# A change to a kernel

A Trainium2 kernel in raw Bass. Each change is traced through the code before it is run; then its result is given, and at the end why.

## The inputs

The reference program's inputs, by name, type and shape:

~~~text
x: float32 [16, 128, 256]
ctx_1024: float32 [16, 128, 256]
mask_1x1xSxS2_if1: int32 [1, 1, 128, 128]
mask_BxSxS2_fk0: float32 [16, 128, 128]
g_xattn: float32 [2]
g_ffn: float32 [2]
L0_xattn_Wq: float32 [256, 256]
L0_xattn_bq: float32 [256]
L0_xattn_Wk: float32 [256, 256]
L0_xattn_bk: float32 [256]
L0_xattn_Wv: float32 [256, 256]
L0_xattn_bv: float32 [256]
L0_xattn_Wo: float32 [256, 256]
L0_xattn_bo: float32 [256]
L0_ffn_Wg: float32 [8, 256, 256]
L0_ffn_Wu: float32 [8, 256, 256]
L0_ffn_Wd: float32 [8, 256, 256]
L0_ffn_Wr: float32 [256, 8]
L0_ffn_temperature: float32 [1]
L1_xattn_Wq: float32 [256, 256]
L1_xattn_bq: float32 [256]
L1_xattn_Wk: float32 [256, 256]
L1_xattn_bk: float32 [256]
L1_xattn_Wv: float32 [256, 256]
L1_xattn_bv: float32 [256]
L1_ffn_wg: float32 [256, 8]
L1_ffn_w1: float32 [8, 256, 1024]
L1_ffn_w2: float32 [8, 1024, 256]
~~~

## The kernel

This version passes the check below. Parts that the changes do not touch are left out, as marked.

~~~python
import math
from contextlib import ExitStack
import numpy as np
import concourse.bass as bass
from concourse import mybir
ALU = mybir.AluOpType
ACT = mybir.ActivationFunctionType
AX = mybir.AxisListType
F32 = mybir.dt.float32
F32R = mybir.dt.float32r
BF16 = mybir.dt.bfloat16
I32 = mybir.dt.int32
P = 128
B, S, D = 16, 128, 256
K2 = D // P
H, DH = 16, 16
T = B * S
GB = 4
G = B // GB
GT = GB * S
UNITS = 2 * B
E = 8
# ... lines 23 to 26 left out
NH = B // 2
PARTS = 4
# ... lines 29 to 31 left out
ROW = D + 4
# ... lines 33 to 40 left out
C_ID, C_TRI, C_ODD, C_IDX, C_REV, C_TOK, C_OWN, C_END = 0, 128, 256, 257, 257 + 128, 257 + 256, 257 + 272, 257 + 288
# ... lines 42 to 56 left out
        self.sem, self.per = sem, per
# ... lines 58 to 68 left out
        self.last = 0
# ... lines 70 to 73 left out
def block_kernel(nc, x, ctxT, maskf, mask0, gx, gf, wa0, bcols, bv0, bo0, w0, wrs, temp, wa1, bv1,
                 w1, w2, const, out, slots, kept):
    with ExitStack() as ctx:
        def sem(name):
            return ctx.enter_context(nc.semaphore(name))
        def sb(name, cols, dt=F32):
            return ctx.enter_context(nc.sbuf_tensor(name, [P, cols], dt))
        psum = ctx.enter_context(nc.psum_tensor("psum", [P, 8, 512], F32))
        ps = psum
        MX, ST, TL, GA, UP, DN = 0, 2, 4, 5, 6, 7
        x_all = sb("x_all", B * ROW).rearrange("p (t c) -> p t c", c=ROW)
        cst = sb("cst", C_N)
        ident = cst[:, C_ID:C_ID + P]
        neg_ident = sb("neg_ident", P)
        parity = sb("parity", 2)
        ones_r = sb("ones_r", P, F32R)
# ... lines 90 to 98 left out
        wr_raw = sb("wr_raw", 2 * K2 * E).rearrange("p (l k n) -> p l k n", l=2, k=K2)
# ... lines 100 to 122 left out
        wr = [w.rearrange("p (l k n) -> p l k n", l=2, k=K2) for w in pair(2 * K2 * P)]
# ... lines 124 to 142 left out
        def fcut(cols):
            wat[0] += cols
            assert wat[0] <= WORK, wat
            return work[:, wat[0] - cols:wat[0]]
# ... lines 147 to 185 left out
        p1T = fcut(GT).rearrange("p (b q) -> p b q", b=GB)
        lg1T = fcut(GT)
# ... lines 188 to 194 stand in the diff
        xn_a = [fcut(D) for _ in range(GB)]
        stB = fcut(6 * GB).rearrange("p (n s) -> p n s", s=6)
# ... lines 197 to 202 left out
        raw4 = [fcut(4096).rearrange("p (a n) -> p a n", a=2) for _ in range(2)]
        xd = [fcut(D) for _ in range(2)]
# ... lines 205 to 209 left out
        def reciprocal_root(dve, step, var, r, t):
            step(dve.tensor_scalar(t, var, EPS, None, ALU.add))
            step(dve.tensor_scalar(r.bitcast(I32), t.bitcast(I32), -0.5, float(0x5f3759df), ALU.mult, ALU.add))
            for _ in range(3):
                step(dve.tensor_tensor(u := scratch[:, 0:r.shape[1]], r, r, ALU.mult))
                step(dve.scalar_tensor_tensor(u, u, -0.5, t, ALU.mult, ALU.mult))
                step(dve.scalar_tensor_tensor(r, u, 1.5, r, ALU.add, ALU.mult))
        def alone(eng):
            eng.sem_inc(s_passed, 1)
        s_mask0 = sem("mask0_loaded")
        s_const, s_small, s_bias = sem("const_loaded"), sem("small_loaded"), sem("column_biases_loaded")
# ... lines 221 to 223 left out
        s_setup = Steps(sem("vector_setup_step"), 0)
        s_wa_hi, s_wa_lo = sem("attn_weights_high"), sem("attn_weights_low")
# ... lines 226 to 231 stand in the diff
        k_hi, k_lo, k_m = sem("k_high"), sem("k_low"), sem("k_masked")
        v_ok = sem("v_ready")
# ... lines 234 to 253 left out
        def signal(name, per):
            sg[name] = Signal(sem(name), per)
# ... lines 256 to 268 stand in the diff
        s1, s1m, m1 = sem("scores1_ready"), sem("scores1_masked"), sem("max1_ready")
        e1 = sem("probs1_ready")
        t1, p1_ok = sem("probs1_transposed"), sem("probs1T_ready")
        a1 = sem("attn1_ready")
        x3 = sem("x3_ready")
        l1, l1c, l1t = sem("logits1_ready"), sem("logits1_copied"), sem("logits1_transposed")
        ex1, r1e = sem("gate_shift_ready"), sem("gate_exp_ready")
        oh1, loc1, dest = sem("onehot_ready"), sem("places_ready"), sem("rows_ready")
        s_xs = [sem(f"{n}_slots_loaded") for n in ("first", "second", "other")]
        s_raw4 = [sem(f"expert1_weights_loaded{i}") for i in range(2)]
        w4_hi, w4_l1, w4_l2 = signal("expert1_high", 4), signal("expert1_w1_low", 2), signal("expert1_w2_low", 2)
# ... lines 280 to 305 left out
        def routed_at(b):
            return b // GB - 1 if b % GB == 0 and 0 < b // GB <= G else None
        def norm_at(b):
            if routed_at(b) is not None:
                h = b // 2 + 2
            elif b % 2 and routed_at(b - 1) is None:
# ... lines 312 to 315 left out
        def runs(n):
            return 0 <= n < NF
# ... lines 318 to 324 stand in the diff
                sp.dma_start(c_half[h % 2], ctxT[:, h * HT:(h + 1) * HT].rearrange("(k p) t -> p k t", p=P)
                             ).then_inc(s_c[h % 2], 16)
            def weights(m):
                sp.dma_start(wa0_raw[:, m, :, :], wa0[m].rearrange("(k p) n -> p k n", p=P)).then_inc(s_waraw[m], 16)
            def x_load(i, a, z):
                sp.dma_start(x_all[:, a:z, 0:D], x[a:z].rearrange("b s d -> s b d")).then_inc(s_x[i], 16)
# ... lines 331 to 344 left out
            for i, b in enumerate((bv0, bo0, bv1)):
                sp.dma_start(biasr[:, i * D:(i + 1) * D], b.rearrange("(a d) -> a d", a=1).to_broadcast([P, D])
                             ).then_inc(s_small, 16)
            sp.dma_start(wr_raw, wrs.rearrange("l (k p) e -> p l k e", p=P)).then_inc(s_small, 16)
            for a, i, n in ((gx, 0, 2), (gf, 2, 2), (temp, 4, 1)):
                sp.dma_start(scal[:, i:i + n], a.rearrange("(a d) -> a d", a=1).to_broadcast([P, n])
                             ).then_inc(s_small, 16)
# ... lines 352 to 386 left out
            def base_out(g):
                sp.wait_ge(x3, GB * g + GB)
# ... lines 389 to 451 left out
        def _(act):
# ... lines 453 to 524 left out
            def normalise_a(g):
                act.wait_ge(sa, g + 1)
                if g:
                    act.wait_ge(nat, GB * g)
                else:
                    act.wait_ge(x1t, B)
                for t in range(g * GB, (g + 1) * GB):
                    act.activation(xn_a[t % GB], x_all[:, t, 0:D], ACT.Identity, bias=shiftA[:, t:t + 1], scale=rstdA[:, t:t + 1]
                                   ).then_inc(na, 1)
            def ctx3_high(g):
                act.wait_ge(s_c3, g * 16 + 16)
                if g:
                    act.wait_ge(pk3, 2 * g)
                    act.wait_ge(pv3, 2 * g)
                act.activation(cT[0], c_in, ACT.Copy).then_inc(c3_hi, 1)
# ... lines 540 to 576 left out
            def logits_copy(g):
# ... lines 578 to 580 left out
                act.activation(lgT[0:E, :], ps[0:E, MX, :], ACT.Copy).then_inc(lgc, 1)
            for b in range(GB, STEPS):
                fa, fb = experts_of(b)
                nxt = (b + 1) // 2 + 1
                ahead, group, chosen = nxt < NH, routed_at(b), routed_at(b - 1)
# ... lines 586 to 630 left out
                if group is not None:
                    sigmoid_exp(group)
            w4_hi.credit(act)
            def split(g, i, a):
                act.wait_ge(s_raw4[i], 32 * g + 32)
                if not isinstance(g, int) or (g, i) != (0, 0):
                    act.wait_ge(d4.sem, d4.before(g, i + 1))
                act.activation(w4[i][0][:, a, :], raw4[i][:, a, :], ACT.Copy).then_inc(w4_hi.sem, 1)
            def xa_high(g):
                for c in range(2):
                    act.wait_ge(nat, GB * g + 2 * c + 2)
# ... lines 642 to 654 stand in the diff
                    if g:
                        act.wait_ge(a1, 2 * g)
                    act.activation(v1[:, 2 * c:2 * c + 2, :], ps[:, 2 + c, :].rearrange("p (b n) -> p b n", b=2), ACT.Copy
                                   ).then_inc(v1_ok, 1)
            def k1_evict(g):
                for m in range(2):
                    act.wait_ge(pk3, 2 * g + m + 1)
                    if g:
                        act.wait_ge(s1, g)
                    act.activation(k1[:, m, :], ps[:, m, :], ACT.Identity, bias=biasc[:, 6 + m:7 + m]).then_inc(k1_ok, 1)
            def q1_evict(g):
                for m in range(2):
                    act.wait_ge(pq3, 2 * g + m + 1)
                    act.activation(q1[:, m, :], ps[:, m, :], ACT.Identity, bias=bq1s[:, m:m + 1], scale=1.0 / 16
                                   ).then_inc(q1_ok, 1)
            def exponentials1(g):
                act.wait_ge(m1, g + 1)
                if g:
                    act.wait_ge(x3, GB * g)
                for b in range(GB):
                    act.activation(sc1[:, b, :], sc1[:, b, :], ACT.Exp, bias=nmax[:, b:b + 1], accum_out=sum1[:, b:b + 1]
                                   ).then_inc(e1, 1)
            def probs_copy(g):
                act.wait_ge(t1, g + 1)
                if g:
                    act.wait_ge(a1, 2 * g)
                act.activation(p1T, ps[:, 4, :].rearrange("p (b q) -> p b q", b=GB), ACT.Copy).then_inc(p1_ok, 1)
            def xb_high(g):
                for c in range(2):
                    act.wait_ge(nbt, GB * g + 2 * c + 2)
                    if g:
                        act.wait_ge(l1, g)
                    act.activation(two_seqs(xnT_b[0], c), in_bank(mix_banks(g) + c), ACT.Copy).then_inc(nb_hi, 1)
            def logits1_copy(g):
                act.wait_ge(l1, g + 1)
                if g:
                    act.wait_ge(l1t, g)
                act.activation(lg1T[0:E, :], ps[0:E, gate_bank(g), :], ACT.Copy).then_inc(l1c, 1)
            def gate_exp(g):
                act.wait_ge(ex1, g + 1)
                act.activation(r3[3], r3[2], ACT.Exp).then_inc(r1e, 1)
# ... lines 696 to 713 left out
            exponentials1(0)
            silu(28, 0)
            xa_high(1)
            h_high(28, 0)
            probs_copy(0)
            silu(28, 1)
            ctx3_high(1)
            h_high(28, 1)
            silu(29, 0)
            h_high(29, 0)
# ... lines 724 to 730 stand in the diff
            silu(30, 1)
            logits1_copy(0)
            h_high(30, 1)
            k1_evict(1)
            silu(31, 0)
            gate_exp(0)
            h_high(31, 0)
            q1_evict(1)
            silu(31, 1)
            normalise_a(2)
# ... lines 741 to 775 stand in the diff
                act.wait_ge(xd_t.sem, xd_t.now(g, i + 1))
                act.wait_ge(h1.sem, h1.before(g, 8 * i + 8))
# ... lines 778 to 790 left out
            def turn(g, last):
                for i in range(2):
                    nxt = (g, 1) if i == 0 else (g + 1, 0)
                    more = i == 0 or not last
# ... lines 795 to 809 left out
        def _(dve):
            su = s_setup
            def step(ins):
                dve.wait_ge(vs.sem, vs.done(ins))
            def weights_low(n):
                m = ORDER0[n]
                dve.wait_ge(s_wa_hi, n + 1)
                dve.tensor_tensor(wa[1][:, m, :, :], wa0_raw[:, m, :, :], wa[0][:, m, :, :], ALU.subtract).then_inc(s_wa_lo, 1)
# ... lines 818 to 840 left out
            def small_ready():
# ... lines 842 to 845 left out
                dve.wait_ge(su.sem, su.last)
# ... lines 847 to 849 left out
            def moments0(h):
# ... lines 851 to 853 left out
                dve.wait_ge(vs.sem, vs.last)
# ... lines 855 to 908 left out
            def o_low(b):
                dve.wait_ge(oT_hi, b + 1)
                dve.tensor_tensor(oT[1], front(TL), oT[0], ALU.subtract).then_inc(oT_lo, 1)
# ... lines 912 to 914 left out
            def add_residual(b):
# ... lines 916 to 918 left out
                dve.scalar_tensor_tensor(xo, ps[:, TL, 256:512], tgate[:, 0:1], xo, ALU.mult, ALU.add).then_inc(x1, 1)
# ... lines 920 to 934 left out
            def x1_low(b):
                dve.wait_ge(x1_hi, b + 1)
                sel = slice(b % GB * P, (b % GB + 1) * P)
                dve.tensor_tensor(xnF[b // GB % 2][1][:, :, sel], front(x1_bank(b)), xnF[b // GB % 2][0][:, :, sel],
                                  ALU.subtract).then_inc(x1_lo, 1)
# ... lines 940 to 944 left out
            def h_low(n, m):
                i = 2 * n + m
                dve.wait_ge(hh, i + 1)
                dve.tensor_tensor(hT[n % 2][1][:, m, :], gu[i % 2], hT[n % 2][0][:, m, :], ALU.subtract).then_inc(hl, 1)
            def accumulate(n, half):
# ... lines 950 to 955 left out
                for j in range(2):
                    t = 2 * half + j
                    ins = dve.scalar_tensor_tensor(x_all[:, g * GB + t, 0:D], ps[:, DN, j * D:(j + 1) * D],
# ... lines 959 to 965 left out
            def over_e(col):
                return col.rearrange("p (t o) -> p t o", o=1).to_broadcast([P, GB, E])
# ... lines 968 to 975 left out
            def routing_z(g):
                dve.wait_ge(lgt, g + 1)
# ... lines 978 to 983 stand in the diff
                seq(dve.scalar_tensor_tensor(rt[6], rt[1], 0.0, rt[6], ALU.is_le, ALU.mult))
                dve.wait_ge(r_inh, g + 1)
                seq(dve.tensor_scalar(rt[2], rt[2], 1.0, None, ALU.add))
                seq(dve.reciprocal(rt[2], rt[2]))
                seq(dve.tensor_scalar(rt[2], rt[2], -GOLD, None, ALU.add))
                dve.scalar_tensor_tensor(rt[3], rt[2], -1.0, rt[2], ALU.mult, ALU.max).then_inc(r_dist, 1)
            def zones(g):
                dve.wait_ge(r_in, g + 1)
                seq(dve.tensor_tensor(rt[4], rt[4], rt[6], ALU.mult))
                seq(dve.tensor_reduce(rs[0], r[4], AX.X, ALU.add))
# ... lines 994 to 1010 left out
            def stats_a(g, col):
                dve.wait_ge(ac, 2 * E * (g + 1))
                for b in range(GB):
                    vs.done(dve.bn_stats(stA[:, col + b, :], x_all[:, g * GB + b, 0:D]))
            def moments_a(g, col):
                dve.wait_ge(vs.sem, vs.last)
                for b in range(GB):
                    vs.done(dve.bn_aggr(mvA[:, g * GB + b, :], stA[:, col + b, :]))
                dve.wait_ge(vs.sem, vs.last)
            def root_a(first, groups):
                sel = slice(first * GB, (first + groups) * GB)
                reciprocal_root(dve, step, mvA[:, sel, 1:2].rearrange("p n o -> p (n o)"), rstdA[:, sel],
                                newtonA[:, 0:groups * GB])
                dve.scalar_tensor_tensor(shiftA[:, sel], mvA[:, sel, 0:1].rearrange("p n o -> p (n o)"), -1.0, rstdA[:, sel],
                                         ALU.mult, ALU.mult).then_inc(sa, groups)
# ... lines 1026 to 1036 left out
            dve.wait_ge(su.sem, su.last)
# ... lines 1038 to 1042 left out
            dve.wait_ge(s_small, 16 * 7)
# ... lines 1044 to 1073 left out
            for b in range(GB, STEPS):
                fa, fb = experts_of(b)
                nxt = (b + 1) // 2 + 1
                ahead, group, chosen = nxt < NH, routed_at(b), routed_at(b - 1)
# ... lines 1078 to 1140 left out
                    else:
                        q_low(nxt, TL)
                if runs(fb):
# ... lines 1144 to 1149 stand in the diff
                    else:
                        v_add(nxt, TL)
                if runs(fb):
                    h_low(fb, 1)
                if group is not None:
                    distance(group)
                if runs(fb - 1):
                    accumulate(fb - 1, 1)
            def xa_low(g):
                for c in range(2):
                    dve.wait_ge(na_hi, 2 * g + c + 1)
                    dve.tensor_tensor(two_seqs(xnT[1], c), in_bank(2 + c), two_seqs(xnT[0], c), ALU.subtract
                                      ).then_inc(na_lo, 1)
            def mask_and_max(g):
# ... lines 1164 to 1174 left out
            def attention_gates(g):
                dve.wait_ge(e1, GB * g + GB)
                step(dve.reciprocal(gsc, sum1))
                step(dve.tensor_scalar(gsc, gsc, tgate[:, 1:2], None, ALU.mult))
            def add_attention(g):
                for b in range(GB):
                    dve.wait_ge(a1, 2 * g + b // 2 + 1)
                    dve.wait_ge(xv, g * GB + b + 1)
                    xo = x_all[:, g * GB + b, 0:D]
                    dve.scalar_tensor_tensor(xo, ps[:, mix_banks(g) + b // 2, (b % 2) * D:(b % 2 + 1) * D], gsc[:, b:b + 1],
                                             xo, ALU.mult, ALU.add).then_inc(x3, 1)
            def moments_b(g):
                dve.wait_ge(x3, GB * g + GB)
                for b in range(GB):
                    vs.done(dve.bn_stats(stB[:, b, :], x_all[:, g * GB + b, 0:D]))
                dve.wait_ge(vs.sem, vs.last)
                for b in range(GB):
                    vs.done(dve.bn_aggr(mvB[:, b, :], stB[:, b, :]))
                dve.wait_ge(vs.sem, vs.last)
            def root_b(g):
                sel = slice(g * GB, (g + 1) * GB)
                r = x_all[:, sel, D:D + 1].rearrange("p n o -> p (n o)")
                reciprocal_root(dve, step, mvB[:, :, 1:2].rearrange("p n o -> p (n o)"), r, newtonB)
                dve.scalar_tensor_tensor(x_all[:, sel, D + 1:D + 2], mvB[:, :, 0:1], -1.0, x_all[:, sel, D:D + 1],
                                         ALU.mult, ALU.mult).then_inc(sb_ok, 1)
            def xb_low(g):
                for c in range(2):
                    dve.wait_ge(nb_hi, 2 * g + c + 1)
                    dve.tensor_tensor(two_seqs(xnT_b[1], c), in_bank(mix_banks(g) + c), two_seqs(xnT_b[0], c), ALU.subtract
                                      ).then_inc(nb_lo, 1)
            top, rank, gate, row, place = (r3s[i] for i in range(5))
            def over8(col):
                return col.rearrange("p (t o) -> p t o", o=1).to_broadcast([P, GB, E])
            def pick_expert(g):
                lp = ps[:, gate_bank(g), 0:GB * E].rearrange("p (b e) -> p b e", e=E)
                dve.wait_ge(l1t, g + 1)
                step(dve.tensor_reduce(top, lp, AX.X, ALU.max))
                step(dve.tensor_tensor(r3[0], lp, over8(top), ALU.is_equal))
                step(dve.tensor_tensor(r3[0], r3[0], cst[:, C_REV:C_REV + GB * E].rearrange("p (b e) -> p b e", e=E), ALU.mult))
# ... lines 1214 to 1222 stand in the diff
                dve.wait_ge(r1e, g + 1)
                step(dve.tensor_reduce(gate, r3[3], AX.X, ALU.add))
                step(dve.reciprocal(gate, gate))
                step(dve.tensor_scalar(x_all[:, g * GB:(g + 1) * GB, D + 2:D + 3], gate.rearrange("p (b o) -> p b o", o=1),
                                       tgate[:, 3:4], None, ALU.mult))
            def pick_place(g):
                dve.wait_ge(loc1, g + 1)
                step(dve.tensor_tensor(r3[1], ps[:, gate_bank(g), GB * E:2 * GB * E].rearrange("p (b e) -> p b e", e=E),
                                       oh_b[:, :, :], ALU.mult))
                step(dve.tensor_reduce(place, r3[1], AX.X, ALU.add))
                step(dve.tensor_tensor(row, row, place, ALU.add))
                step(dve.scalar_tensor_tensor(row, place, float(CAP), row, ALU.is_lt, ALU.mult))
                dve.tensor_tensor(tok_idx[:, g * GB:(g + 1) * GB], row, cst[:, C_OWN + g * GB:C_OWN + (g + 1) * GB], ALU.add
                                  ).then_inc(dest, 1)
# ... lines 1237 to 1293 left out
            slot_and_gate(0)
            h_mult(31, 1)
            pick_place(0)
# ... lines 1297 to 1299 left out
            accumulate(31, 1)
            mask_and_max(1)
# ... lines 1302 to 1335 stand in the diff
                                      ).then_inc(xd_ok.sem, 1)
            def slots_low(g, i):
                dve.wait_ge(di_hi.sem, di_hi.now(g, i + 1))
                dve.tensor_tensor(slot_cols(diT[i][1]), in_bank(6 + i), slot_cols(diT[i][0]), ALU.subtract
                                  ).then_inc(di_lo.sem, 1)
            def split_w2(g, i):
                dve.wait_ge(w4_hi.sem, w4_hi.now(g, 2 * i + 2))
                dve.tensor_tensor(w4[i][1][:, 1, :], raw4[i][:, 1, :], w4[i][0][:, 1, :], ALU.subtract).then_inc(w4_l2.sem, 1)
            def hidden_low(g, i, f):
                dve.wait_ge(h1_hi.sem, h1_hi.now(g, 8 * i + f + 1))
                dve.scalar_tensor_tensor(h4[i][1][:, f, :], ps[:, f % 4, 0:CAP], 0.0, h4[i][0][:, f, :], ALU.max, ALU.subtract
                                         ).then_inc(h1_lo.sem, 1)
            def rows_out(g, i, last):
# ... lines 1349 to 1356 left out
                for j in range(2):
# ... lines 1358 to 1360 left out
                    ins = dve.scalar_tensor_tensor(yo[i][j], ps[:, 4 if last and j else 4 + i, j * D:(j + 1) * D], row[:, D + 2:D + 3],
                                                   row[:, 0:D], ALU.mult, ALU.add)
                    ins.then_inc(y4.sem if j else ds4.sem, 1)
            def turn(g, last):
                for i in range(2):
                    nxt = (g, 1) if i == 0 else (g + 1, 0)
                    more = i == 0 or not last
                    for f in range(8):
                        hidden_low(g, i, f)
                    if more:
                        slots_low(*nxt)
                        split_w2(*nxt)
                    rows_out(g, i, last and i == 1)
# ... lines 1374 to 1379 stand in the diff
        @block.tensor
        def _(pe):
            THREE = ((0, 0), (0, 1), (1, 0))
            def product(dst, left, right, last_of=None):
                n = 0
                for k in range(K2):
                    for i, j in THREE:
                        mm = pe.matmul(dst, left(i, k), right(j, k), start=(n == 0), stop=(n == 3 * K2 - 1))
                        n += 1
                return mm
# ... lines 1390 to 1395 left out
            def v_project(h, bank):
                pe.wait_ge(c_lo, h + 1)
                for s in range(2):
                    mm = product(ps[:, bank, s * D:(s + 1) * D], lambda i, k: cH[h % 2][i][:, k, s * P:(s + 1) * P],
                                 lambda j, k: wa[j][:, 2, k, :])
                mm.then_inc(pj_v, 1)
            def xn_transpose(h, bank):
                pe.wait_ge(ln0, 2 * h + 2)
                for s in range(2):
                    for k in range(K2):
                        mm = pe.transpose(ps[:, bank, s * 256 + k * P:s * 256 + (k + 1) * P], xn0[s][:, k * P:(k + 1) * P], ident)
                mm.then_inc(xt_tr, 1)
# ... lines 1408 to 1412 left out
            def hide_for_max(u):
                if u:
# ... lines 1415 to 1420 stand in the diff
            def hide_shifted(u):
                if u:
                    pe.wait_ge(ex, u)
                for j in range(2):
                    pe.matmul(ps[:, ST + j, :], ident_b[:, :], hide[:, 1:2, :].to_broadcast([P, 4, P]), start=True, stop=False,
                              skip_group_check=True)
            def scores_for_max(u):
# ... lines 1428 to 1432 left out
                for m in range(2):
                    for j in range(2):
                        r = 32 * (2 * gp + j)
                        mm = pe.matmul(ps[:, MX + j, m * 256:(m + 1) * 256], qT[h % 2][r:r + 32, m, t:t + P],
                                       kM[h % 2][r:r + 32, m, :, t:t + P], start=False, stop=True, skip_group_check=True)
                mm.then_inc(sc_q, 1)
# ... lines 1439 to 1451 left out
            def shift(u):
                pe.wait_ge(dg, u + 1)
                for j in range(2):
                    mm = pe.matmul(ps[:, ST + j, :], ones_r[:, :], diag[:, 4 * j:4 * j + 4, :],
                                   start=False, stop=True, skip_group_check=True)
                mm.then_inc(sc_k, 1)
# ... lines 1458 to 1465 left out
            def values(b):
# ... lines 1467 to 1477 left out
                for gp in range(2):
                    for j in range(2):
                        c = 2 * gp + j
                        for s in range(4):
                            head = (s // 2) * 8 + c * 2 + s % 2
                            mm = pe.matmul(ps[32 * s:32 * s + 32, TL, c * P:(c + 1) * P], v0[h % 2][:, b % 2, head, :],
                                           probs[gp][:, 4 * j + s, :], start=True, stop=True, skip_group_check=True)
                mm.then_inc(pv, 1)
            def o_transpose(b):
                pe.wait_ge(o_raw, b + 1)
                for c in range(4):
                    mm = pe.transpose(ps[:, TL, c * P:(c + 1) * P], oT_raw[:, c, :], ident)
                mm.then_inc(o_tr, 1)
            def o_back(b):
                pe.wait_ge(o_n, b + 1)
                for k in range(K2):
                    mm = pe.transpose(ps[:, TL, k * P:(k + 1) * P], o_tok[:, k * P:(k + 1) * P], ident)
                mm.then_inc(o_nt, 1)
# ... lines 1496 to 1498 left out
            def x1_transpose(b):
# ... lines 1500 to 1502 left out
                for k in range(K2):
                    mm = pe.transpose(ps[:, x1_bank(b), k * P:(k + 1) * P], xn1[:, k * P:(k + 1) * P], ident)
                mm.then_inc(x1t, 1)
# ... lines 1506 to 1522 left out
            def down(n, half):
# ... lines 1524 to 1531 left out
                for j in range(2):
                    t = 2 * half + j
                    mm = product(ps[:, DN, j * D:(j + 1) * D], lambda a, k: hT[n % 2][a][:, k, t * P:(t + 1) * P],
                                 lambda c, k: w2s[n % 2][c][:, GU + k * D:GU + (k + 1) * D])
                mm.then_inc(dn, 1)
# ... lines 1537 to 1544 stand in the diff
            pe.wait_ge(s_wa_lo, 1)
            k_project(0, GA)
            pe.wait_ge(s_const, 16)
# ... lines 1548 to 1593 left out
            for b in range(GB, STEPS):
# ... lines 1595 to 1622 left out
                group = routed_at(b)
# ... lines 1624 to 1659 left out
            def transposes3(g, xn3, bank, ready, done):
                for b in range(GB):
                    pe.wait_ge(ready, GB * g + b + 1)
                    for k in range(K2):
                        mm = pe.transpose(ps[:, bank + b // 2, (b % 2) * 256 + k * P:(b % 2) * 256 + (k + 1) * P],
                                          xn3[b][:, k * P:(k + 1) * P], ident)
                    mm.then_inc(done, 1)
            def k1_project(g):
                pe.wait_ge(c3_hi, g + 1)
                pe.wait_ge(c3_lo, g + 1)
                if g == 0:
                    pe.wait_ge(r_z, G)
# ... lines 1672 to 1680 left out
            def xa_transpose(g):
                if g:
                    pe.wait_ge(v1_ok, 2 * g)
                transposes3(g, xn_a, 2, na, nat)
            def v1_project(g):
                pe.wait_ge(c3_hi, g + 1)
                pe.wait_ge(c3_lo, g + 1)
                pe.wait_ge(na_hi, 2 * g + 2)
                pe.wait_ge(na_lo, 2 * g + 2)
                for c in range(2):
                    for i in range(2):
                        b = 2 * c + i
                        mm = product(ps[:, 2 + c, i * D:(i + 1) * D], lambda i, k: cT[i][:, k, b * P:(b + 1) * P],
                                     lambda j, k: wa[j][:, 2, k, :])
                    mm.then_inc(pv3, 1)
            def q1_project(g):
                pe.wait_ge(na_hi, 2 * g + 2)
                pe.wait_ge(na_lo, 2 * g + 2)
                pe.wait_ge(k1_ok, 2 * g + 2)
                for m in range(2):
                    product(ps[:, m, :], lambda i, k: wa[i][:, 0, k, m * P:(m + 1) * P], lambda j, k: xnT[j][:, k, :]
                            ).then_inc(pq3, 1)
            def scores1(g):
                pe.wait_ge(q1_ok, 2 * g + 2)
                if g == 1:
                    pe.wait_ge(dest, 1)
                elif g:
                    pe.wait_ge(p1_ok, g)
                for b in range(GB):
                    for k in range(2):
                        mm = pe.matmul(ps[:, 4, b * P:(b + 1) * P], q1[:, k, b * P:(b + 1) * P], k1[:, k, b * P:(b + 1) * P],
                                       start=(k == 0), stop=(k == 1))
                mm.then_inc(s1, 1)
            def probs_transpose(g):
                for b in range(GB):
                    pe.wait_ge(e1, GB * g + b + 1)
                    mm = pe.transpose(ps[:, 4, b * P:(b + 1) * P], sc1[:, b, :], ident)
                mm.then_inc(t1, 1)
            def attend(g):
# ... lines 1720 to 1724 left out
                for b in range(GB):
                    mm = pe.matmul(ps[:, mix_banks(g) + b // 2, (b % 2) * D:(b % 2 + 1) * D], p1T[:, b, :], v1[:, b, :],
                                   start=True, stop=True)
# ... lines 1728 to 1739 stand in the diff
                for b in range(GB):
                    mm = pe.transpose(ps[:, gate_bank(g), b * E:(b + 1) * E], lg1T[0:E, b * P:(b + 1) * P], ident[0:E, 0:E])
                mm.then_inc(l1t, 1)
            def places(g):
                pe.wait_ge(oh1, g + 1)
                place = ps[:, gate_bank(g), GB * E:2 * GB * E].rearrange("p (b e) -> p b e", e=E)
                pe.matmul(place, tri_b[:, :], oh_b[:, :, :], start=True, stop=False)
                for b in range(GB - 1):
                    pe.matmul(place[:, b + 1:GB, :], ones_b[:, :], oh_b[:, b:b + 1, :].to_broadcast([P, GB - 1 - b, E]),
                              start=False, stop=False, skip_group_check=True)
                pe.matmul(place, ones_b[:, :], ones_before[:, :].rearrange("p (o e) -> p o e", o=1).to_broadcast([P, GB, E]),
                          start=False, stop=True).then_inc(loc1, 1)
# ... lines 1752 to 1791 left out
            q1_project(1)
            gate_up(31, 1)
            down(30, 1)
            scores1(1)
# ... lines 1796 to 1799 left out
            pe.wait_ge(ac, 2 * NF)
            def keep_warm(n):
# ... lines 1802 to 1839 stand in the diff
                pe.wait_ge(xd_ok.sem, xd_ok.now(g, 2 * i + 2))
                pe.wait_ge(di_lo.sem, di_lo.before(g, i + 1))
                for j in range(2):
                    for k in range(K2):
                        mm = pe.transpose(ps[:, 6 + i, j * 256 + k * P:j * 256 + (k + 1) * P], xd[j][:, k * P:(k + 1) * P], ident)
                mm.then_inc(xd_t.sem, 1)
            def hidden(g, i, f):
                n = 8 * i + f
                if f == 0:
# ... lines 1849 to 1851 left out
                    pe.wait_ge(w4_l1.sem, w4_l1.now(g, i + 1))
# ... lines 1853 to 1855 left out
            def down4(g, i, last):
                pe.wait_ge(w4_hi.sem, w4_hi.now(g, 2 * i + 2))
                pe.wait_ge(w4_l2.sem, w4_l2.now(g, i + 1))
# ... lines 1859 to 1861 left out
                for j in range(2):
                    bank = 4 if last and j else 4 + i
                    for f in range(8):
                        if j == 0:
                            pe.wait_ge(h1_lo.sem, h1_lo.now(g, 8 * i + f + 1))
                        for n, (a, b) in enumerate(THREE):
                            mm = pe.matmul(ps[:, bank, j * D:(j + 1) * D], h4[i][a][:, f, j * P:(j + 1) * P],
                                           w4[i][b][:, 1, f * D:(f + 1) * D], start=(f == 0 and n == 0), stop=(f == 7 and n == 2))
                    if last and j == 0:
                        mm.then_inc(d4_first, 1)
                mm.then_inc(d4.sem, 1)
# ... lines 1873 to 1884 left out
        def _(pool):
            for s in (w4_l1, out_left):
                s.credit(pool)
            def ctx0_low(h):
                pool.wait_ge(c_hi, h + 1)
                pool.tensor_tensor(cH[h % 2][1], c_half[h % 2], cH[h % 2][0], ALU.subtract).then_inc(c_lo, 1)
# ... lines 1891 to 1905 left out
            def split_parts(n, a, z, high, low):
                i, step = n % 2, (z - a) // PARTS
                for c in range(a, z, step):
                    pool.tensor_copy(w2s[i][0][:, c:c + step], raw[i][:, c:c + step]).then_inc(high, 1)
# ... lines 1910 to 1924 left out
            def router_ready():
                pool.wait_ge(s_small, 16 * 7)
# ... lines 1927 to 1935 stand in the diff
            ctx0_low(0)
            pool.wait_ge(s_const, 16)
# ... lines 1938 to 1942 left out
            for b in range(STEPS):
# ... lines 1944 to 1962 left out
                if b == 2:
                    pool.wait_ge(s_fill, 1)
                    pool.dma_start(slots[0:T, :].rearrange("(t p) c -> p t c", p=P),
                                   fill[:, :].rearrange("p (o c) -> p o c", o=1).to_broadcast([P, T // P, ROW])
                                   ).then_inc(s_disp, 16)
# ... lines 1968 to 1982 left out
            pool.tensor_tensor(wa[1][:, 0:3, :, :], wa1_raw, wa[0][:, 0:3, :, :], ALU.subtract).then_inc(s_wa1_lo, 1)
            def split_w1(g, i):
                pool.wait_ge(w4_hi.sem, w4_hi.now(g, 2 * i + 1))
                pool.tensor_tensor(w4[i][1][:, 0, :], raw4[i][:, 0, :], w4[i][0][:, 0, :], ALU.subtract).then_inc(w4_l1.sem, 1)
            def ctx_low(g):
                pool.wait_ge(c3_hi, g + 1)
                pool.tensor_tensor(cT[1], c_in, cT[0], ALU.subtract).then_inc(c3_lo, 1)
            def dispatch(g):
                pool.wait_ge(dest, g + 1)
                for t in range(g * GB, g * GB + GB):
                    pool.indirect_dma_start(out=slots[:, :], out_offset=bass.IndirectOffsetOnAxis(ap=tok_idx[:, t:t + 1], axis=0),
                                            in_=x_all[:, t, :], in_offset=None).then_inc(s_disp, 16)
            def value_bias(g):
                pool.wait_ge(s_bo, 2)
                for t in range(g * GB, (g + 1) * GB):
                    pool.wait_ge(na, t + 1)
                    pool.tensor_tensor(x_all[:, t, 0:D], x_all[:, t, 0:D], bv1r, ALU.add).then_inc(xv, 1)
            ctx_low(0)
            value_bias(0)
            value_bias(1)
            ctx_low(1)
            value_bias(2)
# ... lines 2005 to 2015 stand in the diff
                for j, rows in enumerate((ds4, y4)):
                    pool.wait_ge(rows.sem, rows.now(g, i + 1))
                    alone(pool)
# ... lines 2019 to 2022 left out
            def rows_have_left(g, i):
                pool.wait_ge(s_sc[i], 32 * g + 32)
                alone(pool)
                pool.sem_inc(out_left.sem, 1)
# ... lines 2027 to 2071 left out
~~~

## The check

Each version is built for the chip and then run in the instruction-level simulator with its race detector on. The run must end, and the outputs must be finite and agree with the reference within bounds. A version can fail by a data race, a semaphore race, a deadlock, NaN or inf, wrong values, a read of memory that it has not written, or a refusal by the build. The simulator fills memory that was never written with NaN and refuses most reads of bytes that still belong to an earlier tile.

## Change 1, to the kernel above

~~~diff
--- before.py
+++ after.py
@@ -188,7 +188,6 @@
         r3 = [fcut(GB * E).rearrange("p (b e) -> p b e", b=GB) for _ in range(4)]
         r3s = [fcut(GB) for _ in range(5)]
         counted = fcut(E)
-        xn_b = [fcut(D) for _ in range(GB)]
         nmax, sum1, gsc = fcut(GB), fcut(GB), fcut(GB)
         assert wat[0] <= fmark + 4096
         wat[0] = fmark + 4096
@@ -226,6 +225,7 @@
         s_bo = sem("bias_gated")
         s_tanh, s_fill, s_wr = sem("tanh_ready"), sem("fill_ready"), sem("router_weights_split")
         s_wr0 = sem("router_weights_high")
+        s_wsum, s_wc = sem("router_weights_summed"), sem("second_router_weights_step")
         c_hi, c_lo = sem("ctx_high"), sem("ctx_low")
         ln0, xt_tr, xt_hi, xt_lo = sem("xn_ready"), sem("xn_transposed"), sem("xnT_high"), sem("xnT_low")
         pj_k, pj_v, pj_q = sem("k_projected"), sem("v_projected"), sem("q_projected")
@@ -256,13 +256,13 @@
             return sg[name]
         s_c3, s_m3, s_wa1, s_base = sem("ctx3_loaded"), sem("mask_loaded"), sem("wa1_loaded"), sem("base_out_written")
         s_wa1_hi, s_wa1_lo = sem("wa1_high"), sem("wa1_low")
-        s_disp = sem("rows_dispatched")
+        s_disp, s_sent = sem("rows_dispatched"), sem("last_rows_sent")
         c3_hi, c3_lo = sem("ctx3_high"), sem("ctx3_low")
         sa, sb_ok = sem("xn2_scale_ready"), sem("xn3_scale_ready")
         xv = sem("x_with_value_bias")
         na, nat = sem("xn2_ready"), sem("xn2_transposed")
         na_hi, na_lo = sem("xn2T_high"), sem("xn2T_low")
-        nb, nbt = sem("xn3_ready"), sem("xn3_transposed")
+        nbt = sem("x3_transposed")
         nb_hi, nb_lo = sem("xn3T_high"), sem("xn3T_low")
         pk3, pv3, pq3 = sem("k1_projected"), sem("v1_projected"), sem("q1_projected")
         k1_ok, v1_ok, q1_ok = sem("k1_ready"), sem("v1_ready"), sem("q1_ready")
@@ -318,7 +318,7 @@
         def mix_banks(g):
             return 0 if g == 0 else 6
         def gate_bank(g):
-            return 4 if g == 0 else 5
+            return (4, 5, 5, 1)[g]
         @block.sync
         def _(sp):
             def ctx0_load(h):
@@ -642,13 +642,6 @@
                     if g:
                         act.wait_ge(pq3, 2 * g)
                     act.activation(two_seqs(xnT[0], c), in_bank(2 + c), ACT.Copy).then_inc(na_hi, 1)
-            def normalise_b(g):
-                act.wait_ge(sb_ok, g + 1)
-                if g:
-                    act.wait_ge(nbt, GB * g)
-                for t in range(g * GB, (g + 1) * GB):
-                    act.activation(xn_b[t % GB], x_all[:, t, 0:D], ACT.Identity, bias=x_all[:, t, D + 1:D + 2],
-                                   scale=x_all[:, t, D:D + 1]).then_inc(nb, 1)
             def v1_evict(g):
                 for c in range(2):
                     act.wait_ge(pv3, 2 * g + c + 1)
@@ -724,7 +717,6 @@
             silu(29, 1)
             v1_evict(1)
             h_high(29, 1)
-            normalise_b(0)
             xb_high(0)
             silu(30, 0)
             h_high(30, 0)
@@ -741,35 +733,33 @@
             h_high(31, 1)
             ctx3_high(2)
             exponentials1(1)
-            def turn3(ga, gb):
-                more = ga is not None and ga + 1 < G
-                probs_copy(gb)
-                if ga is None:
-                    act.wait_ge(a1, 2 * G)
-                    split(0, 0, 0)
-                    split(0, 0, 1)
-                else:
-                    q1_evict(ga)
-                    if more:
-                        normalise_a(ga + 1)
-                    v1_evict(ga)
-                normalise_b(gb)
-                xb_high(gb)
-                if more:
-                    ctx3_high(ga + 1)
-                logits1_copy(gb)
-                if ga is not None:
-                    exponentials1(ga)
-                gate_exp(gb)
-                if more:
-                    xa_high(ga + 1)
-                if more:
-                    k1_evict(ga + 1)
             xa_high(2)
             k1_evict(2)
-            turn3(2, 1)
-            turn3(3, 2)
-            turn3(None, 3)
+            probs_copy(1)
+            q1_evict(2)
+            xb_high(1)
+            normalise_a(3)
+            v1_evict(2)
+            ctx3_high(3)
+            exponentials1(2)
+            logits1_copy(1)
+            probs_copy(2)
+            xa_high(3)
+            gate_exp(1)
+            k1_evict(3)
+            q1_evict(3)
+            xb_high(2)
+            exponentials1(3)
+            v1_evict(3)
+            logits1_copy(2)
+            probs_copy(3)
+            gate_exp(2)
+            xb_high(3)
+            logits1_copy(3)
+            gate_exp(3)
+            act.wait_ge(a1, 2 * G)
+            split(0, 0, 0)
+            split(0, 0, 1)
             for s in (di_hi, h1_hi):
                 s.credit(act)
             def slots_high(g, i):
@@ -978,6 +968,14 @@
                 if g:
                     dve.wait_ge(s_wexp, g)
                 dve.tensor_scalar(rt[1], ps[:, MX + 1, 0:GB * E], scal[:, 5:6], -80.0, ALU.mult, ALU.max).then_inc(r_z, 1)
+            def router_centred():
+                dve.wait_ge(s_wsum, 1)
+                sums = ps[:, MX + 1, 64:64 + E].rearrange("p (o e) -> p o e", o=1).to_broadcast([P, K2, E])
+                dve.scalar_tensor_tensor(wr_raw[:, 1, :, :], sums, -1.0 / D, wr_raw[:, 1, :, :], ALU.mult, ALU.add).then_inc(s_wc, 1)
+                dve.wait_ge(s_wc, 1)
+                dve.tensor_copy(wr[0][:, 1, :, 0:E], wr_raw[:, 1, :, :]).then_inc(s_wc, 1)
+                dve.wait_ge(s_wc, 2)
+                dve.tensor_tensor(wr[1][:, 1, :, 0:E], wr_raw[:, 1, :, :], wr[0][:, 1, :, 0:E], ALU.subtract).then_inc(s_wc, 1)
             def distance(g):
                 dve.wait_ge(r_z, g + 1)
                 seq(dve.tensor_scalar(rt[6], rt[1], Z_LO, None, ALU.is_ge))
@@ -1144,6 +1142,8 @@
                     h_mult(fb, 1)
                 if group is not None:
                     routing_z(group)
+                if group == 0:
+                    router_centred()
                 if ahead:
                     if b % 2:
                         xn_low(nxt, TL)
@@ -1214,9 +1214,11 @@
                 step(dve.tensor_reduce(rank, r3[0], AX.X, ALU.max))
                 if g:
                     dve.wait_ge(loc1, g)
-                dve.tensor_tensor(r3[2], lp, over8(top), ALU.subtract).then_inc(ex1, 1)
-                dve.wait_ge(ex1, g + 1)
+                step(dve.tensor_tensor(r3[2], lp, over8(top), ALU.subtract))
                 dve.tensor_tensor(oh_b[:, :, :], r3[0], over8(rank), ALU.is_equal).then_inc(oh1, 1)
+                dve.wait_ge(sb_ok, g + 1)
+                dve.tensor_tensor(r3[2], r3[2], x_all[:, g * GB:(g + 1) * GB, D:D + 1].to_broadcast([P, GB, E]), ALU.mult
+                                  ).then_inc(ex1, 1)
             def slot_and_gate(g):
                 dve.wait_ge(oh1, g + 1)
                 step(dve.scalar_tensor_tensor(row, rank, -float(CAP), cst[:, C_END + g * GB:C_END + (g + 1) * GB], ALU.mult, ALU.add))
@@ -1302,34 +1304,41 @@
             def first_split(a, done):
                 dve.wait_ge(w4_hi.sem, w4_hi.now(0, a + 1))
                 dve.tensor_tensor(w4[0][1][:, a, :], raw4[0][:, a, :], w4[0][0][:, a, :], ALU.subtract).then_inc(done, 1)
-            def turn3(ga, gb):
-                more = ga is not None and ga + 1 < G
-                if more:
-                    stats_a(ga + 1, 0)
-                    moments_a(ga + 1, 0)
-                    root_a(ga + 1, 1)
-                attention_gates(gb)
-                add_attention(gb)
-                moments_b(gb)
-                root_b(gb)
-                if ga is not None:
-                    mask_and_max(ga)
-                xb_low(gb)
-                if ga is None:
-                    first_split(0, w4_l1.sem)
-                pick_expert(gb)
-                slot_and_gate(gb)
-                pick_place(gb)
-                if more:
-                    xa_low(ga + 1)
             xa_low(2)
-            turn3(2, 1)
-            turn3(3, 2)
-            turn3(None, 3)
+            stats_a(3, 0)
+            moments_a(3, 0)
+            root_a(3, 1)
+            attention_gates(1)
+            add_attention(1)
+            moments_b(1)
+            xb_low(1)
+            mask_and_max(2)
+            root_b(1)
+            xa_low(3)
+            pick_expert(1)
+            slot_and_gate(1)
+            pick_place(1)
+            attention_gates(2)
+            add_attention(2)
+            moments_b(2)
+            xb_low(2)
+            mask_and_max(3)
+            root_b(2)
+            pick_expert(2)
+            attention_gates(3)
+            add_attention(3)
+            slot_and_gate(2)
+            pick_place(2)
+            moments_b(3)
+            xb_low(3)
+            root_b(3)
+            pick_expert(3)
+            slot_and_gate(3)
+            pick_place(3)
             for s in (xd_ok, di_lo, w4_l2, h1_lo, y4, ds4, idx4):
                 s.credit(dve)
-            dve.wait_ge(s_disp, 16 * B + 16)
-            first_split(1, w4_l2.sem)
+            dve.wait_ge(s_sent, 1)
+            first_split(0, w4_l1.sem)
             def first_slots_norm():
                 for j in range(2):
                     dve.tensor_scalar(xd[j], xs[:, j, 0:D], xs[:, j, D:D + 1], xs[:, j, D + 1:D + 2], ALU.mult, ALU.add
@@ -1374,6 +1383,7 @@
             dve.wait_ge(s_xs[0], 16)
             first_slots_norm()
             slots_low(0, 0)
+            first_split(1, w4_l2.sem)
             with dve.Fori(0, E // 2 - 1) as g:
                 turn(g, False)
             turn(E // 2 - 1, True)
@@ -1415,6 +1425,7 @@
                     pe.wait_ge(mx_ok, u)
                 if u % 8 == 3 and u > 8:
                     pe.wait_ge(r_z, u // 8)
+                    pe.wait_ge(s_wc, 1)
                 for j in range(2):
                     pe.matmul(ps[:, MX + j, :], ident_b[:, :], hide[:, 0:1, :].to_broadcast([P, 4, P]), start=True, stop=False,
                               skip_group_check=True)
@@ -1537,8 +1548,16 @@
             def logits0(g):
                 pe.wait_ge(mx_ok, min(UNITS, 2 * GB * (g + 1) + 3))
                 product(ps[:, MX, :], lambda i, k: wr[i][:, 0, k, :], lambda j, k: xnF[g % 2][j][:, k, :]).then_inc(lg, 1)
+            def router_sums():
+                pe.wait_ge(s_small, 16 * 7)
+                for c in range(K2):
+                    mm = pe.matmul(ps[:, MX + 1, 64:64 + E], ones_r[:, :].bitcast(F32), wr_raw[:, 1, c, :], start=(c == 0),
+                                   stop=(c == K2 - 1))
+                mm.then_inc(s_wsum, 1)
             def logits0_transpose(g):
                 pe.wait_ge(lgc, g + 1)
+                if g == 0:
+                    router_sums()
                 for t in range(GB):
                     mm = pe.transpose(ps[:, MX + 1, t * E:(t + 1) * E], lgT[0:E, t * P:(t + 1) * P], ident[0:E, 0:E])
                 mm.then_inc(lgt, 1)
@@ -1728,12 +1747,19 @@
                     if b % 2:
                         mm.then_inc(a1, 1)
             def xb_transpose(g):
-                transposes3(g, xn_b, mix_banks(g), nb, nbt)
+                for b in range(GB):
+                    pe.wait_ge(x3, GB * g + b // 2 * 2 + 2)
+                    for k in range(K2):
+                        mm = pe.transpose(ps[:, mix_banks(g) + b // 2, (b % 2) * 256 + k * P:(b % 2) * 256 + (k + 1) * P],
+                                          x_all[:, g * GB + b, k * P:(k + 1) * P], ident)
+                    mm.then_inc(nbt, 1)
             def logits1(g):
                 pe.wait_ge(nb_hi, 2 * g + 2)
                 pe.wait_ge(nb_lo, 2 * g + 2)
-                if g > 1:
-                    pe.wait_ge(dest, g)
+                if g == 0:
+                    pe.wait_ge(s_wc, 3)
+                if g == 2:
+                    pe.wait_ge(dest, 2)
                 product(ps[:, gate_bank(g), :], lambda i, k: wr[i][:, 1, k, :], lambda j, k: xnT_b[j][:, k, :]).then_inc(l1, 1)
             def logits1_transpose(g):
                 pe.wait_ge(l1c, g + 1)
@@ -1802,38 +1828,39 @@
                 for _ in range(n):
                     pe.matmul(ps[:, 0, :], ident_b[:, :], hide[:, 0:1, :].to_broadcast([P, 4, P]), start=True, stop=True,
                               skip_group_check=True)
-            def turn3(ga, gb):
-                more, last = ga is not None and ga + 1 < G, ga is None
-                probs_transpose(gb)
-                if last:
-                    keep_warm(2)
-                attend(gb)
-                if last:
-                    keep_warm(22)
-                else:
-                    q1_project(ga)
-                    v1_project(ga)
-                    scores1(ga)
-                xb_transpose(gb)
-                if more:
-                    xa_transpose(ga + 1)
-                else:
-                    keep_warm(5)
-                logits1(gb)
-                if not more:
-                    keep_warm(2)
-                logits1_transpose(gb)
-                if more:
-                    k1_project(ga + 1)
-                else:
-                    keep_warm(4)
-                places(gb)
             xa_transpose(2)
             k1_project(2)
-            turn3(2, 1)
-            turn3(3, 2)
-            turn3(None, 3)
-            keep_warm(44)
+            probs_transpose(1)
+            attend(1)
+            q1_project(2)
+            xb_transpose(1)
+            v1_project(2)
+            scores1(2)
+            logits1(1)
+            xa_transpose(3)
+            probs_transpose(2)
+            logits1_transpose(1)
+            k1_project(3)
+            attend(2)
+            places(1)
+            q1_project(3)
+            xb_transpose(2)
+            scores1(3)
+            v1_project(3)
+            logits1(2)
+            probs_transpose(3)
+            logits1_transpose(2)
+            keep_warm(2)
+            attend(3)
+            places(2)
+            xb_transpose(3)
+            keep_warm(8)
+            logits1(3)
+            keep_warm(2)
+            logits1_transpose(3)
+            keep_warm(6)
+            places(3)
+            keep_warm(48)
             for s in (xd_t, h1, d4):
                 s.credit(pe)
             def slots_transposed(g, i):
@@ -1927,9 +1954,9 @@
                 for i in range(2):
                     pool.memset(wr[i].bitcast(F32), 0.0).then_inc(s_wr0, 1)
                 pool.wait_ge(s_wr0, 2)
-                pool.tensor_copy(wr[0][:, :, :, 0:E], wr_raw).then_inc(s_wr0, 1)
+                pool.tensor_copy(wr[0][:, 0, :, 0:E], wr_raw[:, 0, :, :]).then_inc(s_wr0, 1)
                 pool.wait_ge(s_wr0, 3)
-                pool.tensor_tensor(wr[1][:, :, :, 0:E], wr_raw, wr[0][:, :, :, 0:E], ALU.subtract).then_inc(s_wr, 1)
+                pool.tensor_tensor(wr[1][:, 0, :, 0:E], wr_raw[:, 0, :, :], wr[0][:, 0, :, 0:E], ALU.subtract).then_inc(s_wr, 1)
             def x_with_bias(b):
                 pool.wait_ge(ln0, b + 1)
                 pool.tensor_tensor(x_all[:, b, 0:D], x_all[:, b, 0:D], bo0r, ALU.add).then_inc(xb_ok, 1)
@@ -2005,11 +2032,13 @@
             pool.wait_ge(s_disp, 16)
             ctx_low(2)
             dispatch(0)
+            ctx_low(3)
             value_bias(3)
-            ctx_low(3)
             dispatch(1)
             dispatch(2)
             dispatch(3)
+            alone(pool)
+            pool.sem_inc(s_sent, 1)
             def scatter(g, i):
                 pool.wait_ge(idx4.sem, idx4.now(g, i + 1))
                 alone(pool)
~~~

### Trace

1. Hunks in order.
- `xn_b` is removed from `work`.
- New semaphores `s_wsum`, `s_wc`, `s_sent`; `nb` is removed.
- `gate_bank` becomes `(4, 5, 5, 1)`.
- ACT: `normalise_b` goes, and `turn3` is unrolled, with `split(0, 0, *)` last.
- DVE: `router_centred` reads bank `MX + 1` = 1, columns 64:72, and rewrites `wr_raw[:, 1]` and `wr[*][:, 1]`.
- DVE: `pick_expert` scales `r3[2]` by rstd, the tail is unrolled, `s_sent` replaces the `s_disp` wait, and the `first_split` calls move.
- PE: an `s_wc` wait in `hide_for_max`, new `router_sums`, `xb_transpose` reading `x_all`, new `logits1` waits, unrolled tail.
- Pool: splits router layer 0 only, swaps `ctx_low(3)` and `value_bias(3)`, adds `s_sent`.

2. Mathematics. The product of (x − mean)·rstd with W equals rstd·x·(W − column mean). `router_sums` adds over 128 partitions and K2 = 2 chunks, which is D = 256 rows, and the factor is −1/D. Rstd is positive, so the argmax is kept, and `r3[2]` is scaled before `Exp`. The values agree. The fill of `ones_r` is left out.

3. `router_sums` and `router_centred`.
- The matmul is fp32 on both sides after `bitcast(F32)` and writes [128, 8] to bank 1.
- The transposes into columns 0:32 follow on PE, and `lgt` fires after them. `routing_z(0)` waits on `lgt` (`dve.wait_ge(lgt, g + 1)`), and `router_centred` comes after it, so DVE does not read bank 1 during those writes.
- Bank 1 is next written by `hide_for_max(11)`, which waits `s_wc >= 1`.
- The DVE operation has one PSUM input, which is legal.
- The steps chain on `s_wc` 1 and 2, and `logits1(0)` waits for 3.
- The Pool memsets of `wr` precede the layer-0 split, which `logits0` needs. The `s_wr` wait is left out.

4. `xb_transpose` waits `x3 >= 4g + 2` for b = 0, 1 and `4g + 4` for b = 2, 3. Bank `mix + b//2` is therefore overwritten only after both `add_attention` reads of it. `x3` has one producer, DVE, so each threshold is met by one instruction.

5. `pick_expert`: `sb_ok >= g + 1` follows `root_b(g)`, which precedes it in every unrolled group. `r3[2]` is stepped before the multiply. `r3[2]` of g−1 is released by `r1e` in `slot_and_gate(g-1)`, earlier on DVE.

6. Bank 1 as the gate bank for g = 3. The last earlier reader is `q1_evict(3)`; `scores1(3)` waits `q1_ok >= 8` and precedes `logits1(3)` on PE. That closes the reuse, so no `dest` wait is needed for the bank. `keep_warm` writes bank 0, whose reader `q1_evict(3)` is also finished. Bank 5: `logits1(2)` waits `dest >= 2`, the last DVE read for g = 1.

7. Shared buffers for g = 2 → 3.
- `oh_b`: `pick_expert(3)` waits `loc1 >= 3`.
- `lg1T`: `logits1_copy(3)` waits `l1t >= 3`.
- `xnT_b[0]`: `xb_high(3)` waits `l1 >= 3`.
- `xnT_b[1]`: `xb_low(3)` follows `nb_hi`.
- `q1`: `q1_evict(3)` waits `pq3`, and `q1_project(3)` comes after `scores1(2)` on PE.
- `v1`: `v1_evict(3)` waits `a1 >= 6`, which is `attend(2)`.

8. `sc1`, `sum1`, `nmax`. `exponentials1(g)` waits `x3 >= 4g`, so `attention_gates(g-1)` has read `sum1`. `mask_and_max(2)` writes `sc1` after `add_attention(1)`, which needed `a1` and hence `probs_transpose(1)`. `probs_transpose(2)` overwrites bank 4 after `e1`, which follows `m1`. `scores1(3)` waits `p1_ok >= 3`. Each reuse has its wait.

9. Banks 6 and 7. `attend(2)` overwrites what `xb_high(1)` and `xb_low(1)` read; `logits1(1)` waits `nb_hi`, `nb_lo >= 4` and precedes it on PE. `attend(3)` follows `logits1(2)` in the same way. Banks 2 and 3: `xa_transpose(3)` waits `v1_ok >= 6`, and `v1_project(3)` waits `na_*`. Banks 0 and 1: `k1_project(3)` overwrites the q1 result for g = 2. `scores1(2)` waited `q1_ok >= 6` before it, which closes this.

10. Deadlock walk, in PE order.
- `xb_transpose(1)` needs `add_attention(1)`, which needs `attend(1)` and `value_bias(1)`; both are earlier.
- `v1_project(2)` needs `ctx_low(2)` and `xa_low(2)`, both available.
- ACT runs `xb_high(1)`, `normalise_a(3)` (`sa` 4 from `root_a(3)`, `nat >= 12`), `v1_evict(2)`, then `ctx3_high(3)` (`pk3`, `pv3 >= 6`).
- `logits1(1)` needs `xb_low(1)`. `probs_transpose(2)` needs `exponentials1(2)`, which needs `mask_and_max(2)`.
- `logits1_copy(1)` and `probs_copy(2)` follow PE order.
- DVE `xa_low(3)` needs `xa_high(3)`, after `probs_copy(2)`, which PE has supplied.
- `k1_project(3)` needs `ctx_low(3)`, behind `dispatch(0)`, which needs only `dest >= 1`.
- `gate_exp(1)` needs `pick_expert(1)`, which needs `l1t` 2, issued before `k1_project(3)`.
- `q1_project(3)` needs `k1_evict(3)`, after `gate_exp(1)`.
- `xb_transpose(2)` needs `add_attention(2)`, after `pick_place(1)`, which needs `places(1)`, earlier on PE.
- `xb_high(2)` precedes `exponentials1(3)`; DVE runs `xb_low(2)` and then `mask_and_max(3)` after `scores1(3)`.
- `attend(3)` precedes `places(2)`, and `add_attention(3)` precedes `pick_place(2)`.
No cycle appears.

11. Pool `value_bias(3)` writes `x_all` rows 12:16 after `na`. `xb_transpose(3)` reads them after `x3`, which follows `xv`. `dispatch(g)` reads rows after `dest`.

12. `s_sent`. The old wait `s_disp >= 272` covered the completion of all dispatch DMAs. The new increment is a `sem_inc` after the DMAs are issued. The Trainium skill, "PSUM — Partial Sum Buffer", states that a sequencer increment is no completion signal, so `s_sent` marks issue only. Do later DVE writes touch dispatch sources? The sources are `x_all` and `tok_idx`. The next printed writes go to `w4[0][1]` and `xd`. `first_slots_norm` waits `s_xs[0]`, whose load lines and `s_disp` wait are left out. No printed write hits a dispatch source before that wait.

13. Aliasing. `raw4` and `xd` are cut from `work`, and the place of `w4` is left out. Both ACT splits now come after `gate_exp(3)`, later than before, and still wait `a1 >= 8`, `s_raw4`. `first_split(1)` now follows `slots_low(0, 0)` and the credits. It waits `w4_hi.now(0, 2)`, and `down4` waits `w4_l2`. `first_split(0)` increments `w4_l1` as before. Removing `xn_b` shifts only `nmax`, `sum1` and `gsc` within the fixed 4096 region.

14. Semaphore ordering of `s_sent`: one increment, from Pool after `alone(pool)`, and one wait for 1, so only that increment can meet it. `s_wc` and `s_wsum` each have a single producer.

15. Weighing. No printed line shows a certain fault. The riskiest new access is `logits1(3)` writing bank 1 with no `dest` wait, closed by `pe.wait_ge(q1_ok, 2 * g + 2)` in `scores1(3)`. The remaining risks lie in unprinted lines: what the dropped `s_disp` wait protected, the aliasing in `work`, and the fp32 view of `ones_r`. The forecast is a pass with moderate confidence; a data race is the next most likely outcome.

Verdict before the run: it passes the check (chance of passing: 60 in 100).

### Result

The version passed the check.

## Why change 1 passed

A near version failed with a data race:

~~~text
PsumBankConflict: PSUM bank conflict (core 0): PE WRITE(psum) and the earlier DVE READ(psum) both use PSUM bank 6, partitions 0-31, and nothing orders them: the earlier instruction is DVE instruction #1029 and engine PE is only synchronized with DVE instructions through #1028.
[cut]
~~~

From that version to this one:

~~~diff
--- before.py
+++ after.py
@@ -1748,5 +1748,10 @@
                         mm.then_inc(a1, 1)
             def xb_transpose(g):
-                transposes3(g, [x_all[:, g * GB + b, 0:D] for b in range(GB)], mix_banks(g), x3, nbt)
+                for b in range(GB):
+                    pe.wait_ge(x3, GB * g + b // 2 * 2 + 2)
+                    for k in range(K2):
+                        mm = pe.transpose(ps[:, mix_banks(g) + b // 2, (b % 2) * 256 + k * P:(b % 2) * 256 + (k + 1) * P],
+                                          x_all[:, g * GB + b, k * P:(k + 1) * P], ident)
+                    mm.then_inc(nbt, 1)
             def logits1(g):
                 pe.wait_ge(nb_hi, 2 * g + 2)
~~~

The weak point is `xb_transpose`. It now reads `x_all` directly and writes its transposes into banks `mix_banks(g) + b // 2`, which `add_attention` reads just before. Two sequences share each bank: b = 0 and 1 use columns 0:256 and 256:512.

The near version used `transposes3` with `x3` as `ready`, so b = 0 waited only for `x3 >= GB * g + 1`. That covers the DVE read for b = 0 but not the read for b = 1 in the same bank. The message fits: PE writes bank 6 while synchronized through DVE #1028, one short of #1029. The likely pair is `xb_transpose(1)` at b = 0 (wait 5) and the second read of `add_attention(1)` (increment 6).

The rule comes from the message and from the Trainium skill, "PSUM — Partial Sum Buffer". Two engines on one bank × quadrant collide even on disjoint columns, so the guard goes by bank.

`pe.wait_ge(x3, GB * g + b // 2 * 2 + 2)` gives 6, 6, 8, 8 for g = 1, so both reads of a bank finish first. In the original kernel, `normalise_b` waited on `sb_ok`, behind `moments_b`'s `x3 >= GB * g + GB`. The change removed that chain. The chip: not run.

The trace in hindsight. Step 4 decided it: thresholds 4g + 2 and 4g + 4 cover both reads of each bank.

Step 12 says "The next printed writes go to `w4[0][1]` and `xd`". After `s_sent`, `slots_low(0, 0)` also writes `diT[0][1]`, but only after the `s_xs[0]` wait, so the conclusion stands. 

Steps 2, 3, 12 and 13 rested on left-out lines: the `ones_r` fill, the `s_wr` wait, the `s_xs` loads and the place of `w4`. Step 8 assumed the body of `mask_and_max`, which is left out.

The pass settles these doubts for the simulator, together with the dropped `s_disp` wait, the `work` aliasing and the fp32 view of `ones_r`.

To carry over. When a change removes a stage between a PSUM reader and the next PE write to that bank, list the waits the stage carried. Check that the new wait covers every read of the whole bank, not just the columns being overwritten.
